# A change to a kernel

A Trainium2 kernel in raw Bass. Each change is traced through the code before it is run; then its result is given, and at the end why.

## The inputs

From the reference program:

~~~python
kernel_name = 'mk_adj_preln_d2_adj_r2_13f6dd'
~~~

The reference program's inputs, by name, type and shape:

~~~text
x: float32 [2048, 512]
adj: float32 [2048, 2048]
L0_gnn_adj_scaling_factor: float32 []
L0_gnn_weight: float32 [512, 512]
L0_gnn_wgt_alpha: float32 []
L0_gnn_act_alpha: float32 []
L0_gnn_act_alpha2: float32 []
~~~

## The kernel

This version passes the check below. Parts that the changes do not touch are left out, as marked.

~~~python
import numpy as np
import concourse.bass as bass
from concourse import mybir
from contextlib import ExitStack
P = 128
N = 2048
D = 512
T = N // P
KD = D // P
W = N // 2
B = W // P
UNITS = 2 * T
PAIR = 2 * N
RING = 6
EARLY = 6
ACT_LEVELS = 2 ** 4 - 1
WGT_LEVELS = 2 ** 3 - 1
SA = 256.0
SG = 256.0
SZ = 32.0
GROUPS = (0, 2, 6, 10, T)
LATE_GROUPS = (0, 13, 15, T)
MAGIC = 1.5 * 2.0 ** 23
EPS = 1e-5
ACT_COPIES = 4
def gnn_kernel(nc, x, adj, adj_scale, weight, wgt_alpha, act_alpha, act_alpha2, out):
    f32, f16 = mybir.dt.float32, mybir.dt.float16
    ALU, ACT = mybir.AluOpType, mybir.ActivationFunctionType
    ds = bass.ds
    ctx = ExitStack()
    with ctx:
        def sb(name, cols, dt=f32):
            return ctx.enter_context(nc.sbuf_tensor(name, [P, cols], dt))
        def pb(name, cols, dt=f32):
            return ctx.enter_context(nc.psum_tensor(name, [P, cols], dt))
        def sem(name):
            return ctx.enter_context(nc.semaphore(name))
        at = sb("at", T * PAIR, f16)
        feat = sb("feat", T * D)
# ... lines 40 to 45 left out
        tmp = sb("tmp", 2 * D)
# ... lines 47 to 49 left out
        mean_of = sb("mean_of", P)
# ... lines 51 to 57 left out
        mv3 = mv[:, :].rearrange("p (t two) -> p t two", two=2)
        pause = sb("pause", 1)
# ... lines 60 to 62 left out
        nt2 = sb("nt2", 2 * T)
        rowsum = sb("rowsum", UNITS)
        mask = sb("mask", T)
        rd = sb("rd", T)
        shift = sb("shift", T)
        cz = sb("cz", T)
        wstat = sb("wstat", 4)
        def late(tile, off, cols, dt):
            v = at[:, tile * PAIR + off:tile * PAIR + off + cols * (2 if dt == f32 else 1)]
            return v.bitcast(f32) if dt == f32 else v
        acc = late(15, 0, N, f32)
        w_raw = late(14, 0, KD * D, f32)
        w_int = late(13, 0, KD * D, f16)
        hq = [late(13, 2048 + 1024 * k, 2 * D, f16) for k in range(2)]
        xq = [late(12, 2048 * k, 2 * D, f32) for k in range(2)]
        sq = [late(11, 2048 * k, 2 * D, f32) for k in range(2)]
        hT = [late(10, 1024 * k, 2 * D, f16) for k in range(2)]
        ps_a = pb("ps_a", 2 * D)
        ps_b = pb("ps_b", 2 * D)
        ps_p = pb("ps_p", 2 * D)
        ps_h = pb("ps_h", D)
        ps_m = pb("ps_m", D)
        BANK = [ps_a[:, 0:D], ps_a[:, D:2 * D], ps_b[:, 0:D], ps_b[:, D:2 * D], ps_h[:, :], ps_m[:, :],
                ps_p[:, 0:D], ps_p[:, D:2 * D]]
        def turn_bank(u):
            return ps_a if u < EARLY or u % 2 == 0 else ps_b
        def turn_before(u):
            return u if u <= EARLY else u - 1
        hT_ps_bank = [ps_h[:, :].bitcast(f16), ps_m[:, :].bitcast(f16)]
        def sup_bank(t):
            return ps_b[:, (t % 2) * D:(t % 2 + 1) * D]
        def l0_bank(r):
            return ps_p[:, (r % 2) * D:(r % 2 + 1) * D]
        scal_in = sem("scal_in")
        w_in = [sem("w_in0"), sem("w_in1")]
        x_in = [sem(f"x_in{n}") for n in range(T // 2)]
        a_arr = [sem(f"a_arr{k}") for k in range(RING)]
        s_arr = [sem(f"s_arr{k}") for k in range(4)]
        x1_stored = [sem(f"x1_stored{t}") for t in range(T)]
        x1_back = [sem(f"x1_back{k}") for k in range(4)]
        out_stored = sem("out_stored")
        consts = sem("consts")
        chain = sem("chain")
# ... lines 106 to 122 left out
        sup_clamped = sem("sup_clamped")
        sq_ready = sem("sq_ready")
        turned = sem("turned")
        rs_done = sem("rs_done")
        athi = sem("athi")
        atlo = sem("atlo")
        acc_done = sem("acc_done")
        col_ps = sem("col_ps")
        prod_done = sem("prod_done")
        x1_ready = sem("x1_ready")
        gt_ready = sem("gt_ready")
        ghi = sem("ghi")
        g_ready = sem("g_ready")
        sum_ready = sem("sum_ready")
        shi = sem("shi")
        slo = sem("slo")
        half_used = sem("half_used")
        z_ps = sem("z_ps")
        zhi = sem("zhi")
# ... lines 142 to 144 left out
        block = ctx.enter_context(nc.Block())
        x_tiles = x.rearrange("(t p) d -> p t d", p=P)
        out_tiles = out.rearrange("(t p) d -> p t d", p=P)
        feat3 = feat[:, :].rearrange("p (t d) -> p t d", d=D)
        at4 = at[:, :].rearrange("p (r two i) -> p r two i", two=2, i=N)
        def unit_in(u):
            k = u % RING
            return a_in[:, k * W:(k + 1) * W] if k < 4 else splitf[:, (k - 4) * W:(k - 3) * W]
        SLOT = (2, 3, 0, 1)
        def sum_in(v):
            k = SLOT[v % 4]
            return a_in[:, k * W:(k + 1) * W]
        def used(v):
            return v - v // T + 1
        def part(k, lo):
            return split[:, (2 * k + lo) * W:(2 * k + lo + 1) * W]
        def at_half(r, lo, h):
            return at[:, r * PAIR + lo * N + h * W:r * PAIR + lo * N + (h + 1) * W]
        def at_block(r, lo, j):
            return at[:, ds(r * PAIR + lo * N + j * P, P)]
        def at_across(h, lo, j):
            return at4[:, B * h:B * (h + 1), lo, j * P:(j + 1) * P]
        def g_part(t, lo):
            return featp[:, ds(t * 2 * D + lo * D, D)]
        def z_part(j, lo):
            if j < B:
                return small[:, (2 * j + lo) * D:(2 * j + lo + 1) * D]
            return zp[:, (2 * (j - B) + lo) * D:(2 * (j - B) + lo + 1) * D]
        def arrivals(u):
            return 16 * (u // RING + 1)
        @block.sync
        def _(sp):
            for h in range(2):
                sp.dma_start(w_raw[:, 2 * h * D:2 * (h + 1) * D].rearrange("p (k d) -> p k d", d=D),
                             weight.rearrange("(k p) d -> p k d", p=P)[:, 2 * h:2 * h + 2, :]).then_inc(w_in[h], 16)
            for n in range(T // 2):
                sp.dma_start(feat3[:, 2 * n:2 * n + 2, :], x_tiles[:, 2 * n:2 * n + 2, :]).then_inc(x_in[n], 16)
            def rows(u):
                sp.dma_start(unit_in(u), adj[(u // 2) * P:(u // 2 + 1) * P, (u % 2) * W:(u % 2 + 1) * W])\
                  .then_inc(a_arr[u % RING], 16)
            def rows_again(u):
                sp.wait_ge(turned, u - RING + 1)
                sp.wait_ge(rs_done, u - RING + 1)
                sp.wait_ge(acc_done, u - RING + 1)
                rows(u)
            def store_x1(t):
                sp.wait_ge(x1_ready, t + 1)
                sp.dma_start(out_tiles[:, t:t + 1, :], feat3[:, t:t + 1, :]).then_inc(x1_stored[t], 16)
            def sums(v):
                h, j = v // T, v % T
                sp.dma_start(sum_in(v), adj[j * P:(j + 1) * P, h * W:(h + 1) * W]).then_inc(s_arr[v % 4], 16)
            def first_sums(v, last_user):
                sp.wait_ge(turned, last_user + 1)
                sp.wait_ge(rs_done, last_user + 1)
                sp.wait_ge(acc_done, last_user + 1)
                sums(v)
            for u in range(RING):
                rows(u)
            for u in range(RING, 2 * RING):
                rows_again(u)
            for r in range(10):
                rows_again(2 * r + 2 * RING)
                rows_again(2 * r + 2 * RING + 1)
                store_x1(r)
            first_sums(0, 26)
            first_sums(1, 27)
            store_x1(10)
            store_x1(11)
            first_sums(2, 30)
            first_sums(3, 31)
            store_x1(12)
            for v in range(4, UNITS):
                if v in (4, 5, 6):
                    store_x1(v + 9)
                sp.wait_ge(slo, v - 3)
                sums(v)
            sp.wait_ge(z_ps, 2 * B)
            for k in range(4):
                for t in range(4 * k, 4 * k + 4):
                    sp.wait_ge(x1_stored[t], 16)
                sp.dma_start(feat3[:, 4 * k:4 * k + 4, :], out_tiles[:, 4 * k:4 * k + 4, :]).then_inc(x1_back[k], 16)
            for t in range(T):
                sp.wait_ge(y_out, t + 1)
                sp.dma_start(out_tiles[:, t:t + 1, :], feat3[:, t:t + 1, :]).then_inc(out_stored, 16)
            sp.wait_ge(out_stored, 16 * T)
        @block.gpsimd
        def _(pool):
            nc.gpsimd.memset(mean_of[:, :], 1.0 / P).then_inc(consts, 1)
            nc.gpsimd.memset(ident32[:, :], 0.0).then_inc(consts, 1)
            pool.wait_ge(consts, 2)
            nc.gpsimd.affine_select(out=ident32[:, :], in_=ident32[:, :], compare_op=ALU.not_equal, fill=1.0,
                                    base=0, pattern=[[-1, P]], channel_multiplier=1).then_inc(consts, 1)
            pool.wait_ge(consts, 3)
            nc.gpsimd.tensor_copy(ident[:, :], ident32[:, :]).then_inc(consts, 1)
            def rows_out(n):
                pool.wait_ge(xq_ready, n + 1)
                if n >= 2:
                    pool.wait_ge(hT_ps, n - 1)
                nc.gpsimd.tensor_scalar(hq[n % 2], xq[n % 2], -MAGIC, 1.0, ALU.add, ALU.mult).then_inc(hq_ready, 1)
            def support_out(m):
                pool.wait_ge(sup_clamped, m + 1)
                nc.gpsimd.tensor_scalar(small[:, 2 * m * D:2 * (m + 1) * D], sq[m % 2], -MAGIC, 1.0,
                                        ALU.add, ALU.mult).then_inc(sq_ready, 1)
            def accumulate(u):
                half = acc[:, (u % 2) * W:(u % 2 + 1) * W]
                pool.wait_ge(a_arr[u % RING], arrivals(u))
                if u < 2:
                    nc.gpsimd.tensor_scalar(half, unit_in(u), 0.0, 1.0, ALU.add, ALU.mult).then_inc(acc_done, 1)
                else:
                    pool.wait_ge(acc_done, u - 1)
                    nc.gpsimd.tensor_tensor(half, half, unit_in(u), ALU.add).then_inc(acc_done, 1)
            for n in range(T // 2):
                rows_out(n)
                if n >= 3:
                    support_out(n - 3)
            for m in range(T // 2 - 3, T // 2):
                support_out(m)
            for u in range(UNITS):
                accumulate(u)
        @block.scalar
        def _(act):
            for n, v in enumerate((adj_scale, wgt_alpha, act_alpha, act_alpha2)):
                act.dma_start(scal[:, n:n + 1], v.partition_broadcast(P)).then_inc(scal_in, 16)
            def root(n, a, b):
                act.wait_ge(var_ready, n)
                nc.scalar.activation(nt1[:, a:b], var[:, a:b], ACT.Sqrt).then_inc(sd_ready, 1)
            def row_sum(u):
                act.wait_ge(a_arr[u % RING], arrivals(u))
                if u:
                    act.wait_ge(rs_done, u)
                nc.scalar.activation(junk, unit_in(u), ACT.Copy, accum_out=rowsum[:, u:u + 1]).then_inc(rs_done, 1)
            def hi_turned(u):
                act.wait_ge(turned, u + 1)
                nc.scalar.activation(at_half(u // 2, 0, u % 2), turn_bank(u)[:, :], ACT.Copy, scale=SA)\
                  .then_inc(athi, 1)
            def normalise(n):
                if 2 * n in GROUPS:
                    act.wait_ge(shift_ready, GROUPS.index(2 * n) + 1)
                if n >= 2:
                    act.wait_ge(hq_ready, n - 1)
                for t in (2 * n, 2 * n + 1):
                    last = nc.scalar.activation(xq[n % 2][:, (t % 2) * D:(t % 2 + 1) * D], feat[:, t * D:(t + 1) * D],
                                                ACT.Relu, bias=shift[:, t:t + 1], scale=rd[:, t:t + 1])
                last.then_inc(xn_ready, 1)
            def copy_transposes(m):
                act.wait_ge(hT_ps, m + 1)
                if m >= 2:
                    act.wait_ge(sup_ps, 2 * (m - 1))
                nc.scalar.activation(hT[m % 2], hT_ps_bank[m % 2], ACT.Copy).then_inc(hT_ready, 1)
            def scale_support(m):
                for t in (2 * m, 2 * m + 1):
                    act.wait_ge(sup_ps, t + 1)
                    if m >= 2:
                        act.wait_ge(sq_ready, m - 1)
                    nc.scalar.activation(sq[m % 2][:, (t % 2) * D:(t % 2 + 1) * D], sup_bank(t), ACT.Identity,
                                         bias=pos_magic, scale=c_sup).then_inc(sup_out, 1)
            def group_root(g):
                root(g + 1, GROUPS[g] + (g > 0), GROUPS[g + 1] + 1)
# ... lines 303 to 332 left out
            normalise(7)
            hi_turned(4)
            scale_support(5)
            hi_turned(5)
            scale_support(6)
            scale_support(7)
            for u in range(EARLY):
                row_sum(u)
            for u in range(EARLY, UNITS):
                row_sum(u)
                if u == UNITS - 2:
                    act.wait_ge(col_ps, 1)
                hi_turned(u)
            def late_root(g):
                root(5 + g, 0 if g == 0 else T + LATE_GROUPS[g], T + LATE_GROUPS[g + 1])
            def g_hi(t):
                act.wait_ge(x1_stored[t], 16)
                act.wait_ge(gt_ready, t + 1)
                nc.scalar.activation(g_part(t, 0), tmp[:, (t % 2) * D:(t % 2 + 1) * D], ACT.Relu).then_inc(ghi, 1)
            def sum_hi(v):
                act.wait_ge(sum_ready, v + 1)
                if v >= 2 and (v - 2) % T == T - 1:
                    act.wait_ge(z_ps, B * ((v - 2) // T + 1))
                elif v >= 2:
                    act.wait_ge(half_used, used(v - 2))
                nc.scalar.activation(part(v % 2, 0), sum_in(v), ACT.Copy).then_inc(shi, 1)
            def z_hi(t):
                act.wait_ge(z_ps, t + 1)
                nc.scalar.activation(z_part(t, 0), BANK[t % B], ACT.Copy, scale=cz[:, t:t + 1]).then_inc(zhi, 1)
            late_root(0)
            act.wait_ge(acc_done, UNITS)
            sum_hi(0)
            g_hi(0)
            sum_hi(1)
            g_hi(1)
            g_hi(2)
            late_root(1)
            for v in range(2, T):
                sum_hi(v)
                if v + 1 < T:
                    g_hi(v + 1)
                if v == 2:
                    late_root(2)
            sum_hi(T)
            sum_hi(T + 1)
            for t in range(B):
                z_hi(t)
            for v in range(T + 2, UNITS):
                sum_hi(v)
# ... lines 382 to 384 left out
        def _(dve):
            count = [0]
            def link(ins, fill=None):
                ins.then_inc(chain, 1)
                count[0] += 1
                if fill:
                    fill()
                dve.wait_ge(chain, count[0])
            def newton(n, a, b, fill=()):
                fill = list(fill) + [None] * (5 - len(fill))
                s = (lambda t: t[:, a:b])
                dve.wait_ge(sd_ready, n)
                link(nc.vector.reciprocal(s(inv), s(nt1)), fill[0])
                link(nc.vector.tensor_tensor(s(nt2), s(inv), s(inv), ALU.mult), fill[1])
                link(nc.vector.tensor_tensor(s(nt2), s(nt2), s(var), ALU.mult), fill[2])
                link(nc.vector.tensor_scalar(s(nt2), s(nt2), -0.5, 1.5, ALU.mult, ALU.add), fill[3])
                link(nc.vector.tensor_tensor(s(inv), s(inv), s(nt2), ALU.mult), fill[4])
            nc.vector.memset(pos_magic, MAGIC).then_inc(magic_set, 1)
            def stats(t):
                return st[:, 24 + 6 * (t % 4):30 + 6 * (t % 4)]
            def bn(t):
                if t % 2 == 0:
                    dve.wait_ge(x_in[t // 2], 16)
                return nc.vector.bn_stats(stats(t), feat[:, t * D:(t + 1) * D])
            def aggr(n, fill=None):
                for t in (2 * n, 2 * n + 1):
                    last = nc.vector.bn_aggr(mv[:, 2 * t:2 * t + 2], stats(t))
                link(last, fill)
            def group_var(a, b):
                nc.vector.tensor_scalar(var[:, a + 1:b + 1], mv3[:, a:b, 1], EPS, None, ALU.add).then_inc(var_ready, 1)
            def group_scale(n, a, b, fill=()):
                skip = 1 if a else 0
                newton(n, a + skip, b + 1, fill[:5])
                link(nc.vector.tensor_scalar(rd[:, a:b], inv[:, a + 1:b + 1], c_act, None, ALU.mult),
                     fill[5] if len(fill) > 5 else None)
                nc.vector.scalar_tensor_tensor(shift[:, a:b], mv3[:, a:b, 0], -1.0, rd[:, a:b],
                                               ALU.mult, ALU.mult).then_inc(shift_ready, 1)
            def quantise(n):
                dve.wait_ge(xn_ready, n + 1)
                nc.vector.tensor_scalar(xq[n % 2], xq[n % 2], float(ACT_LEVELS), MAGIC, ALU.min, ALU.add)\
                  .then_inc(xq_ready, 1)
            def copy_transposes(m):
                dve.wait_ge(hT_ps, m + 1)
                dve.wait_ge(sup_ps, 2 * (m - 1))
                nc.vector.tensor_copy(hT[m % 2], hT_ps_bank[m % 2]).then_inc(hT_moved, 1)
            def clip_support(m):
                dve.wait_ge(sup_out, 2 * m + 2)
                nc.vector.tensor_scalar(sq[m % 2], sq[m % 2], MAGIC, MAGIC + ACT_LEVELS, ALU.max, ALU.min)\
                  .then_inc(sup_clamped, 1)
            def round_weights(h):
                half = w_raw[:, 2 * h * D:2 * (h + 1) * D]
                dve.wait_ge(w_scaled, h + 1)
                return nc.vector.tensor_scalar(half, half, MAGIC, MAGIC + WGT_LEVELS, ALU.add, ALU.min)
            def weights_out(h):
                nc.vector.tensor_scalar(w_int[:, 2 * h * D:2 * (h + 1) * D], w_raw[:, 2 * h * D:2 * (h + 1) * D],
                                        MAGIC - WGT_LEVELS, -MAGIC, ALU.max, ALU.add).then_inc(w_ready, 1)
            def lo_turned(u):
                dve.wait_ge(athi, u + 1)
                nc.vector.scalar_tensor_tensor(at_half(u // 2, 1, u % 2), turn_bank(u)[:, :], SA,
                                               at_half(u // 2, 0, u % 2), ALU.mult, ALU.subtract).then_inc(atlo, 1)
            for k in range(KD):
                if k % 2 == 0:
                    dve.wait_ge(w_in[k // 2], 16)
                last = nc.vector.bn_stats(st[:, 6 * k:6 * k + 6], w_raw[:, k * D:(k + 1) * D])
            link(last)
            nc.vector.bn_aggr(wstat[:, 0:2], st[:, 0:6 * KD]).then_inc(wst_ready, 1)
            bn(0)
            dve.wait_ge(wst_ready, 1)
            dve.wait_ge(wst_ps, 1)
            link(nc.vector.tensor_tensor(wstat[:, 2:3], wstat[:, 0:1], ps_m[:, 0:1], ALU.subtract))
            nc.vector.scalar_tensor_tensor(wstat[:, 3:4], wstat[:, 2:3], wstat[:, 2:3], wstat[:, 1:2],
                                           ALU.mult, ALU.add).then_inc(wst_ready, 1)
            link(bn(1))
            aggr(0)
            dve.wait_ge(wst_ps, 2)
            nc.vector.tensor_scalar(var[:, 0:1], ps_m[:, 1:2], float(D * D) / float(D * D - 1), None, ALU.mult)
            group_var(GROUPS[0], GROUPS[1])
            dve.wait_ge(scal_in, 64)
            link(nc.vector.reciprocal(rec[:, :], scal[:, :]), lambda: bn(2))
            def scales():
                nc.vector.tensor_scalar(c_act, rec[:, 2:3], float(ACT_LEVELS), None, ALU.mult)
                nc.vector.tensor_scalar(c_sup, scal[:, 2:3], scal[:, 1:2], 1.0 / WGT_LEVELS, ALU.mult, ALU.mult)
                nc.vector.tensor_scalar(c_out, rec[:, 0:1], scal[:, 0:1], scal[:, 3:4], ALU.mult, ALU.mult)
            def more_scales():
                nc.vector.tensor_scalar(c_sup, c_sup, rec[:, 3:4], None, ALU.mult)
                nc.vector.tensor_scalar(c_out, c_out, 1.0 / (ACT_LEVELS * SA), None, ALU.mult)
            def weights_scale():
                nc.vector.tensor_scalar(c_wgt, inv[:, 0:1], rec[:, 1:2], float(WGT_LEVELS), ALU.mult, ALU.mult)
# ... lines 473 to 514 left out
            clip_support(7)
            def x1_tile(r):
                dve.wait_ge(prod_done, r + 1)
                xr = feat[:, r * D:(r + 1) * D]
                nc.vector.scalar_tensor_tensor(xr, l0_bank(r), c_out, xr, ALU.mult, ALU.add).then_inc(x1_ready, 1)
                dve.wait_ge(x1_ready, r + 1)
                link(nc.vector.bn_stats(stats(r), xr))
                nc.vector.bn_aggr(mv[:, 2 * r:2 * r + 2], stats(r))
            for r in range(12):
                lo_turned(2 * r + EARLY)
                x1_tile(r)
                lo_turned(2 * r + EARLY + 1)
            def late_var(g):
                a, b = LATE_GROUPS[g], LATE_GROUPS[g + 1]
                link(nc.vector.memset(pause[:, :], 0.0))
                nc.vector.tensor_scalar(var[:, T + a:T + b], mv3[:, a:b, 1], EPS, None, ALU.add).then_inc(var_ready, 1)
            def late_scale(g):
                a, b = LATE_GROUPS[g], LATE_GROUPS[g + 1]
                newton(5 + g, 0 if g == 0 else T + a, T + b)
                if g == 0:
                    link(nc.vector.tensor_tensor(inv[:, 0:T], inv[:, 0:T], mask[:, :], ALU.mult))
                    nc.vector.tensor_scalar(cz[:, :], inv[:, 0:T], 0.5 * SZ / (SA * SG), None, ALU.mult)
                link(nc.vector.scalar_tensor_tensor(rd[:, a:b], inv[:, T + a:T + b], SG, inv[:, a:b],
                                                    ALU.mult, ALU.mult))
            x1_tile(12)
            lo_turned(30)
            lo_turned(31)
            rs3 = rowsum[:, :].rearrange("p (t two) -> p t two", two=2)
            dve.wait_ge(rs_done, UNITS)
            dve.wait_ge(col_ps, 1)
            link(nc.vector.tensor_tensor(nt2[:, 0:T], rs3[:, :, 0], rs3[:, :, 1], ALU.add))
            link(nc.vector.tensor_scalar(nt2[:, 0:T], nt2[:, 0:T], 0.5, 1.0, ALU.mult, ALU.add))
            link(nc.vector.scalar_tensor_tensor(nt2[:, 0:T], ps_m[:, 0:T], 0.5 * P, nt2[:, 0:T],
                                                ALU.mult, ALU.add))
            link(nc.vector.tensor_scalar(mask[:, :], nt2[:, 0:T], 0.0, None, ALU.is_gt))
            nc.vector.tensor_scalar(var[:, 0:T], nt2[:, 0:T], 1e-30, None, ALU.max)
            late_var(0)
            late_scale(0)
            def g_tile(t):
                if t >= 2:
                    dve.wait_ge(g_ready, t - 1)
                nc.vector.tensor_scalar(tmp[:, (t % 2) * D:(t % 2 + 1) * D], feat[:, t * D:(t + 1) * D],
                                        mv3[:, t, 0:1], rd[:, t:t + 1], ALU.subtract, ALU.mult).then_inc(gt_ready, 1)
            def g_low(t):
                dve.wait_ge(ghi, t + 1)
                nc.vector.scalar_tensor_tensor(g_part(t, 1), tmp[:, (t % 2) * D:(t % 2 + 1) * D], 0.0, g_part(t, 0),
                                               ALU.max, ALU.subtract).then_inc(g_ready, 1)
            def sum_unit(v):
                h, j = v // T, v % T
                u = sum_in(v)
                u3 = u.rearrange("p (t i) -> p t i", i=P)
                dve.wait_ge(s_arr[v % 4], 16 * (v // 4 + 1))
                link(nc.vector.scalar_tensor_tensor(u3, u3, SA, at_across(h, 0, j), ALU.mult, ALU.add))
                last = nc.vector.tensor_tensor(u3, u3, at_across(h, 1, j), ALU.add)
                if j // B == h:
                    link(last)
                    diag = u[:, (j % B) * P:(j % B + 1) * P]
                    last = nc.vector.scalar_tensor_tensor(diag, ident[:, :], 2 * SA, diag, ALU.mult, ALU.add)
                last.then_inc(sum_ready, 1)
            def sum_lo(v):
                dve.wait_ge(shi, v + 1)
                nc.vector.tensor_tensor(part(v % 2, 1), sum_in(v), part(v % 2, 0), ALU.subtract).then_inc(slo, 1)
            def z_lo(t):
                dve.wait_ge(zhi, t + 1)
                nc.vector.scalar_tensor_tensor(z_part(t, 1), BANK[t % B], cz[:, t:t + 1], z_part(t, 0),
                                               ALU.mult, ALU.subtract).then_inc(z_ready, 1)
            sum_unit(0)
            g_tile(0)
            sum_lo(0)
            g_low(0)
            sum_unit(1)
            x1_tile(13)
            g_tile(1)
            sum_lo(1)
            g_low(1)
            sum_unit(2)
            g_tile(2)
            x1_tile(14)
            late_var(1)
            g_low(2)
            g_tile(3)
            x1_tile(15)
            late_var(2)
            sum_lo(2)
            g_low(3)
            late_scale(1)
            sum_unit(3)
            g_tile(4)
            sum_lo(3)
            g_low(4)
            late_scale(2)
            for v in range(4, T):
                sum_unit(v)
                if v + 1 < T:
                    g_tile(v + 1)
                sum_lo(v)
                if v + 1 < T:
                    g_low(v + 1)
            sum_unit(T)
            sum_unit(T + 1)
            sum_lo(T)
# ... lines 616 to 625 left out
            for t in range(T):
                dve.wait_ge(y_done, t + 1)
                dve.wait_ge(x1_back[t // 4], 16)
                xr = feat[:, t * D:(t + 1) * D]
                nc.vector.scalar_tensor_tensor(xr, BANK[t % 2], 1.0 / (SA * SZ), xr, ALU.mult, ALU.add)\
                  .then_inc(y_out, 1)
        @block.tensor
        def _(pe):
# ... lines 634 to 638 left out
            def keep_warm(products):
                for _ in range(products):
                    nc.tensor.matmul(ps_p[:, D:D + P], mean_of[:, :], mean_of[:, :], start=True, stop=True)
            def wait_copied(m):
                if m < ACT_COPIES:
                    pe.wait_ge(hT_ready, m + 1)
                else:
                    pe.wait_ge(hT_moved, m - ACT_COPIES + 1)
            def support(m):
                wait_copied(m)
                for t in (2 * m, 2 * m + 1):
                    if t >= 2:
                        pe.wait_ge(sup_out, t - 1)
                    for k in range(KD):
                        last = nc.tensor.matmul(sup_bank(t), hT[m % 2][:, ((t % 2) * KD + k) * P:((t % 2) * KD + k + 1) * P],
                                                w_int[:, k * D:(k + 1) * D], start=(k == 0), stop=(k == KD - 1))
                    last.then_inc(sup_ps, 1)
            def transpose_rows(n):
                pe.wait_ge(hq_ready, n + 1)
                if n == 1:
                    pe.wait_ge(c_wgt_ready, 1)
                if n >= 2:
                    wait_copied(n - 2)
                for k in range(2 * KD):
                    last = nc.tensor.transpose(hT_ps_bank[n % 2][:, k * P:(k + 1) * P], hq[n % 2][:, k * P:(k + 1) * P],
                                               ident[:, :])
                last.then_inc(hT_ps, 1)
            def turn(u):
                pe.wait_ge(a_arr[u % RING], arrivals(u))
                if turn_before(u):
                    pe.wait_ge(atlo, turn_before(u))
                if u == EARLY + 1:
                    pe.wait_ge(sup_out, T)
                for k in range(B):
                    last = nc.tensor.transpose(turn_bank(u)[:, k * P:(k + 1) * P], unit_in(u)[:, k * P:(k + 1) * P],
                                               ident32[:, :])
                last.then_inc(turned, 1)
            def layer0(r, js):
                if js[0] == 0:
                    if r >= 2:
                        pe.wait_ge(x1_ready, r - 1)
                    pe.wait_ge(atlo, 2 * r + 2)
                for j in js:
                    if r == 0 and j % 2 == 0:
                        pe.wait_ge(sq_ready, j // 2 + 1)
                    for lo in range(2):
                        last = nc.tensor.matmul(l0_bank(r), at_block(r, lo, j), small[:, j * D:(j + 1) * D],
                                                start=(j == 0 and lo == 0), stop=(j == T - 1 and lo == 1))
                if js[-1] == T - 1:
                    last.then_inc(prod_done, 1)
            keep_warm(26)
            transpose_rows(0)
            keep_warm(8)
            pe.wait_ge(w_ready, 2)
            support(0)
            transpose_rows(1)
# ... lines 695 to 726 left out
            turn(EARLY + 1)
            layer0(1, list(range(B, T)))
            for r in range(2, 14):
                turn(2 * r + EARLY - 2)
                layer0(r, list(range(B)))
                turn(2 * r + EARLY - 1)
                if r == 13:
                    pe.wait_ge(acc_done, UNITS)
                    for k in range(T):
                        last = nc.tensor.matmul(ps_m[:, k:k + 1], acc[:, k * P:(k + 1) * P], mean_of[:, 0:1],
                                                start=True, stop=True)
                    last.then_inc(col_ps, 1)
                layer0(r, list(range(B, T)))
            layer0(14, list(range(T)))
            layer0(15, list(range(T)))
            def second(h, first, k, j, v):
                pe.wait_ge(slo, v + 1)
                if h == 0:
                    pe.wait_ge(g_ready, j + 1)
                for t in range(B):
                    if first:
                        if h == 0:
                            if t == 0:
                                pe.wait_ge(atlo, UNITS)
                            if t >= 6:
                                pe.wait_ge(x1_ready, t + 9)
                        else:
                            pe.wait_ge(z_ready, t + 1)
                    for lo, g_lo in ((0, 0), (0, 1), (1, 0)):
                        last = nc.tensor.matmul(BANK[t], part(k, lo)[:, t * P:(t + 1) * P], g_part(j, g_lo),
                                                start=(first and lo + g_lo == 0), stop=False)
                last.then_inc(half_used, 1)
            def second_last(h, k, j, v):
                pe.wait_ge(slo, v + 1)
                if h == 0:
                    pe.wait_ge(g_ready, j + 1)
                for t in range(B):
                    for lo, g_lo in ((0, 0), (0, 1), (1, 0)):
                        last = nc.tensor.matmul(BANK[t], part(k, lo)[:, t * P:(t + 1) * P], g_part(j, g_lo),
                                                start=False, stop=(lo == 1))
                    last.then_inc(z_ps, 1)
            def sweep(h):
                v = T * h
                second(h, True, 0, 0, v)
                second(h, False, 1, 1, v + 1)
                with pe.Fori(1, T // 2 - 1) as c:
                    for k in range(2):
                        second(h, False, k, 2 * c + k, v + 2 * c + k)
                second(h, False, 0, T - 2, v + T - 2)
                second_last(h, 1, T - 1, v + T - 1)
# ... lines 777 to 796 left out
_INS = ["x", "adj", "L0_gnn_adj_scaling_factor", "L0_gnn_weight", "L0_gnn_wgt_alpha", "L0_gnn_act_alpha",
        "L0_gnn_act_alpha2"]
def kernel(**inputs):
# ... lines 800 to 803 left out
    for name in _INS:
# ... lines 805 to 808 left out
        args.append(nc.dram_tensor(f"in_{name}", a.shape, mybir.dt.from_np(a.dtype), kind="ExternalInput").ap())
    args.append(nc.dram_tensor("out_0", (N, D), mybir.dt.float32, kind="ExternalOutput").ap())
# ... lines 811 to 814 left out
~~~

## The check

Each version is built for the chip and then run in the instruction-level simulator with its race detector on. The run must end, and the outputs must be finite and agree with the reference within bounds. A version can fail by a data race, a semaphore race, a deadlock, NaN or inf, wrong values, a read of memory that it has not written, or a refusal by the build. The simulator fills memory that was never written with NaN and refuses most reads of bytes that still belong to an earlier tile.

## Change 1, to the kernel above

~~~diff
--- before.py
+++ after.py
@@ -13,6 +13,7 @@
 PAIR = 2 * N
 RING = 6
 EARLY = 6
+AHEAD = 14
 ACT_LEVELS = 2 ** 4 - 1
 WGT_LEVELS = 2 ** 3 - 1
 SA = 256.0
@@ -25,7 +26,7 @@
 ACT_COPIES = 4
 def gnn_kernel(nc, x, adj, adj_scale, weight, wgt_alpha, act_alpha, act_alpha2, out):
     f32, f16 = mybir.dt.float32, mybir.dt.float16
-    ALU, ACT = mybir.AluOpType, mybir.ActivationFunctionType
+    ALU, ACT, AXIS = mybir.AluOpType, mybir.ActivationFunctionType, mybir.AxisListType
     ds = bass.ds
     ctx = ExitStack()
     with ctx:
@@ -67,10 +68,12 @@
         shift = sb("shift", T)
         cz = sb("cz", T)
         wstat = sb("wstat", 4)
+        colp = sb("colp", UNITS * B)
+        late_shift = sb("late_shift", T)
+        cols = sb("cols", T)
         def late(tile, off, cols, dt):
             v = at[:, tile * PAIR + off:tile * PAIR + off + cols * (2 if dt == f32 else 1)]
             return v.bitcast(f32) if dt == f32 else v
-        acc = late(15, 0, N, f32)
         w_raw = late(14, 0, KD * D, f32)
         w_int = late(13, 0, KD * D, f16)
         hq = [late(13, 2048 + 1024 * k, 2 * D, f16) for k in range(2)]
@@ -92,11 +95,13 @@
         def sup_bank(t):
             return ps_b[:, (t % 2) * D:(t % 2 + 1) * D]
         def l0_bank(r):
+            if r >= 14:
+                return (ps_h, ps_m)[r - 14][:, :]
             return ps_p[:, (r % 2) * D:(r % 2 + 1) * D]
         scal_in = sem("scal_in")
         w_in = [sem("w_in0"), sem("w_in1")]
         x_in = [sem(f"x_in{n}") for n in range(T // 2)]
-        a_arr = [sem(f"a_arr{k}") for k in range(RING)]
+        a_arr = [sem(f"a_arr{k}") for k in range(AHEAD)]
         s_arr = [sem(f"s_arr{k}") for k in range(4)]
         x1_stored = [sem(f"x1_stored{t}") for t in range(T)]
         x1_back = [sem(f"x1_back{k}") for k in range(4)]
@@ -126,12 +131,11 @@
         rs_done = sem("rs_done")
         athi = sem("athi")
         atlo = sem("atlo")
-        acc_done = sem("acc_done")
-        col_ps = sem("col_ps")
         prod_done = sem("prod_done")
         x1_ready = sem("x1_ready")
         gt_ready = sem("gt_ready")
         ghi = sem("ghi")
+        late_ready = sem("late_ready")
         g_ready = sem("g_ready")
         sum_ready = sem("sum_ready")
         shi = sem("shi")
@@ -148,9 +152,15 @@
         feat3 = feat[:, :].rearrange("p (t d) -> p t d", d=D)
         at4 = at[:, :].rearrange("p (r two i) -> p r two i", two=2, i=N)
         def unit_in(u):
-            k = u % RING
+            if EARLY <= u < AHEAD:
+                tile = (15, 9, 8, 7)[(u - EARLY) // 2]
+                return late(tile, u % 2 * 2 * W, W, f32)
+            k = u % RING if u < EARLY else (u - AHEAD) % RING
             return a_in[:, k * W:(k + 1) * W] if k < 4 else splitf[:, (k - 4) * W:(k - 3) * W]
+        def before(u):
+            return u - AHEAD if u < AHEAD + RING else u - RING
         SLOT = (2, 3, 0, 1)
+        LAST_USER = [max(u for u in range(AHEAD, UNITS) if (u - AHEAD) % RING == k) for k in SLOT]
         def sum_in(v):
             k = SLOT[v % 4]
             return a_in[:, k * W:(k + 1) * W]
@@ -170,8 +180,10 @@
             if j < B:
                 return small[:, (2 * j + lo) * D:(2 * j + lo + 1) * D]
             return zp[:, (2 * (j - B) + lo) * D:(2 * (j - B) + lo + 1) * D]
+        def arr_sem(u):
+            return a_arr[u] if u < AHEAD else a_arr[(u - AHEAD) % RING]
         def arrivals(u):
-            return 16 * (u // RING + 1)
+            return 16 if u < AHEAD else 16 * ((u - AHEAD) // RING + 2)
         @block.sync
         def _(sp):
             for h in range(2):
@@ -181,11 +193,10 @@
                 sp.dma_start(feat3[:, 2 * n:2 * n + 2, :], x_tiles[:, 2 * n:2 * n + 2, :]).then_inc(x_in[n], 16)
             def rows(u):
                 sp.dma_start(unit_in(u), adj[(u // 2) * P:(u // 2 + 1) * P, (u % 2) * W:(u % 2 + 1) * W])\
-                  .then_inc(a_arr[u % RING], 16)
+                  .then_inc(arr_sem(u), 16)
             def rows_again(u):
-                sp.wait_ge(turned, u - RING + 1)
-                sp.wait_ge(rs_done, u - RING + 1)
-                sp.wait_ge(acc_done, u - RING + 1)
+                sp.wait_ge(turned, before(u) + 1)
+                sp.wait_ge(rs_done, before(u) + 1)
                 rows(u)
             def store_x1(t):
                 sp.wait_ge(x1_ready, t + 1)
@@ -196,22 +207,17 @@
             def first_sums(v, last_user):
                 sp.wait_ge(turned, last_user + 1)
                 sp.wait_ge(rs_done, last_user + 1)
-                sp.wait_ge(acc_done, last_user + 1)
                 sums(v)
-            for u in range(RING):
+            for u in range(AHEAD):
                 rows(u)
-            for u in range(RING, 2 * RING):
+            for u in range(AHEAD, UNITS):
                 rows_again(u)
-            for r in range(10):
-                rows_again(2 * r + 2 * RING)
-                rows_again(2 * r + 2 * RING + 1)
-                store_x1(r)
-            first_sums(0, 26)
-            first_sums(1, 27)
-            store_x1(10)
-            store_x1(11)
-            first_sums(2, 30)
-            first_sums(3, 31)
+                if u % 2 and u >= 17:
+                    store_x1((u - 17) // 2)
+            for t in range(8, 12):
+                store_x1(t)
+            for v in range(4):
+                first_sums(v, LAST_USER[v])
             store_x1(12)
             for v in range(4, UNITS):
                 if v in (4, 5, 6):
@@ -245,22 +251,12 @@
                 pool.wait_ge(sup_clamped, m + 1)
                 nc.gpsimd.tensor_scalar(small[:, 2 * m * D:2 * (m + 1) * D], sq[m % 2], -MAGIC, 1.0,
                                         ALU.add, ALU.mult).then_inc(sq_ready, 1)
-            def accumulate(u):
-                half = acc[:, (u % 2) * W:(u % 2 + 1) * W]
-                pool.wait_ge(a_arr[u % RING], arrivals(u))
-                if u < 2:
-                    nc.gpsimd.tensor_scalar(half, unit_in(u), 0.0, 1.0, ALU.add, ALU.mult).then_inc(acc_done, 1)
-                else:
-                    pool.wait_ge(acc_done, u - 1)
-                    nc.gpsimd.tensor_tensor(half, half, unit_in(u), ALU.add).then_inc(acc_done, 1)
             for n in range(T // 2):
                 rows_out(n)
                 if n >= 3:
                     support_out(n - 3)
             for m in range(T // 2 - 3, T // 2):
                 support_out(m)
-            for u in range(UNITS):
-                accumulate(u)
         @block.scalar
         def _(act):
             for n, v in enumerate((adj_scale, wgt_alpha, act_alpha, act_alpha2)):
@@ -269,7 +265,7 @@
                 act.wait_ge(var_ready, n)
                 nc.scalar.activation(nt1[:, a:b], var[:, a:b], ACT.Sqrt).then_inc(sd_ready, 1)
             def row_sum(u):
-                act.wait_ge(a_arr[u % RING], arrivals(u))
+                act.wait_ge(arr_sem(u), arrivals(u))
                 if u:
                     act.wait_ge(rs_done, u)
                 nc.scalar.activation(junk, unit_in(u), ACT.Copy, accum_out=rowsum[:, u:u + 1]).then_inc(rs_done, 1)
@@ -336,21 +332,29 @@
             hi_turned(5)
             scale_support(6)
             scale_support(7)
-            for u in range(EARLY):
-                row_sum(u)
             for u in range(EARLY, UNITS):
-                row_sum(u)
-                if u == UNITS - 2:
-                    act.wait_ge(col_ps, 1)
+                if u < 2 * EARLY:
+                    row_sum(2 * (u - EARLY))
+                    row_sum(2 * (u - EARLY) + 1)
+                else:
+                    row_sum(u)
                 hi_turned(u)
             def late_root(g):
                 root(5 + g, 0 if g == 0 else T + LATE_GROUPS[g], T + LATE_GROUPS[g + 1])
+            def g_tile(t):
+                act.wait_ge(late_ready, 1 + (t >= LATE_GROUPS[1]) + (t >= LATE_GROUPS[2]))
+                if t >= 2:
+                    act.wait_ge(g_ready, t - 1)
+                nc.scalar.activation(tmp[:, (t % 2) * D:(t % 2 + 1) * D], feat[:, t * D:(t + 1) * D], ACT.Relu,
+                                     bias=late_shift[:, t:t + 1], scale=rd[:, t:t + 1]).then_inc(gt_ready, 1)
             def g_hi(t):
                 act.wait_ge(x1_stored[t], 16)
                 act.wait_ge(gt_ready, t + 1)
-                nc.scalar.activation(g_part(t, 0), tmp[:, (t % 2) * D:(t % 2 + 1) * D], ACT.Relu).then_inc(ghi, 1)
+                nc.scalar.activation(g_part(t, 0), tmp[:, (t % 2) * D:(t % 2 + 1) * D], ACT.Copy).then_inc(ghi, 1)
             def sum_hi(v):
                 act.wait_ge(sum_ready, v + 1)
+                if v == 0:
+                    act.wait_ge(turned, UNITS)
                 if v >= 2 and (v - 2) % T == T - 1:
                     act.wait_ge(z_ps, B * ((v - 2) // T + 1))
                 elif v >= 2:
@@ -360,19 +364,22 @@
                 act.wait_ge(z_ps, t + 1)
                 nc.scalar.activation(z_part(t, 0), BANK[t % B], ACT.Copy, scale=cz[:, t:t + 1]).then_inc(zhi, 1)
             late_root(0)
-            act.wait_ge(acc_done, UNITS)
+            g_tile(0)
             sum_hi(0)
             g_hi(0)
+            g_tile(1)
             sum_hi(1)
             g_hi(1)
+            late_root(1)
+            g_tile(2)
             g_hi(2)
-            late_root(1)
+            late_root(2)
             for v in range(2, T):
+                if v + 1 < T:
+                    g_tile(v + 1)
                 sum_hi(v)
                 if v + 1 < T:
                     g_hi(v + 1)
-                if v == 2:
-                    late_root(2)
             sum_hi(T)
             sum_hi(T + 1)
             for t in range(B):
@@ -438,6 +445,13 @@
             def weights_out(h):
                 nc.vector.tensor_scalar(w_int[:, 2 * h * D:2 * (h + 1) * D], w_raw[:, 2 * h * D:2 * (h + 1) * D],
                                         MAGIC - WGT_LEVELS, -MAGIC, ALU.max, ALU.add).then_inc(w_ready, 1)
+            def column_sum(u):
+                dve.wait_ge(athi, u + 1)
+                nc.vector.tensor_reduce(colp[:, u * B:(u + 1) * B],
+                                        turn_bank(u)[:, :].rearrange("p (b i) -> p b i", i=P), AXIS.X, ALU.add)
+            def column_sum_late(u):
+                both = at4[:, u // 2, :, (u % 2) * W:(u % 2 + 1) * W].rearrange("p two (b i) -> p b two i", i=P)
+                nc.vector.tensor_reduce(colp[:, u * B:(u + 1) * B], both, AXIS.XY, ALU.add)
             def lo_turned(u):
                 dve.wait_ge(athi, u + 1)
                 nc.vector.scalar_tensor_tensor(at_half(u // 2, 1, u % 2), turn_bank(u)[:, :], SA,
@@ -521,8 +535,12 @@
                 link(nc.vector.bn_stats(stats(r), xr))
                 nc.vector.bn_aggr(mv[:, 2 * r:2 * r + 2], stats(r))
             for r in range(12):
+                column_sum(2 * r + EARLY)
                 lo_turned(2 * r + EARLY)
                 x1_tile(r)
+                if r < EARLY:
+                    column_sum_late(r)
+                column_sum(2 * r + EARLY + 1)
                 lo_turned(2 * r + EARLY + 1)
             def late_var(g):
                 a, b = LATE_GROUPS[g], LATE_GROUPS[g + 1]
@@ -536,29 +554,30 @@
                     nc.vector.tensor_scalar(cz[:, :], inv[:, 0:T], 0.5 * SZ / (SA * SG), None, ALU.mult)
                 link(nc.vector.scalar_tensor_tensor(rd[:, a:b], inv[:, T + a:T + b], SG, inv[:, a:b],
                                                     ALU.mult, ALU.mult))
+                nc.vector.scalar_tensor_tensor(late_shift[:, a:b], mv3[:, a:b, 0], -1.0, rd[:, a:b],
+                                               ALU.mult, ALU.mult).then_inc(late_ready, 1)
+            link(nc.vector.memset(pause[:, :], 0.0))
+            link(nc.vector.tensor_scalar(colp[:, 0:EARLY * B], colp[:, 0:EARLY * B], 1.0 / SA, None, ALU.mult))
+            column_sum(30)
+            lo_turned(30)
             x1_tile(12)
-            lo_turned(30)
+            column_sum(31)
             lo_turned(31)
             rs3 = rowsum[:, :].rearrange("p (t two) -> p t two", two=2)
+            link(nc.vector.memset(pause[:, :], 0.0))
+            nc.vector.tensor_reduce(cols[:, :], colp[:, :].rearrange("p (r t) -> p t r", t=T), AXIS.X, ALU.add)
             dve.wait_ge(rs_done, UNITS)
-            dve.wait_ge(col_ps, 1)
             link(nc.vector.tensor_tensor(nt2[:, 0:T], rs3[:, :, 0], rs3[:, :, 1], ALU.add))
+            link(nc.vector.tensor_tensor(nt2[:, 0:T], nt2[:, 0:T], cols[:, :], ALU.add))
             link(nc.vector.tensor_scalar(nt2[:, 0:T], nt2[:, 0:T], 0.5, 1.0, ALU.mult, ALU.add))
-            link(nc.vector.scalar_tensor_tensor(nt2[:, 0:T], ps_m[:, 0:T], 0.5 * P, nt2[:, 0:T],
-                                                ALU.mult, ALU.add))
             link(nc.vector.tensor_scalar(mask[:, :], nt2[:, 0:T], 0.0, None, ALU.is_gt))
             nc.vector.tensor_scalar(var[:, 0:T], nt2[:, 0:T], 1e-30, None, ALU.max)
             late_var(0)
             late_scale(0)
-            def g_tile(t):
-                if t >= 2:
-                    dve.wait_ge(g_ready, t - 1)
-                nc.vector.tensor_scalar(tmp[:, (t % 2) * D:(t % 2 + 1) * D], feat[:, t * D:(t + 1) * D],
-                                        mv3[:, t, 0:1], rd[:, t:t + 1], ALU.subtract, ALU.mult).then_inc(gt_ready, 1)
             def g_low(t):
                 dve.wait_ge(ghi, t + 1)
-                nc.vector.scalar_tensor_tensor(g_part(t, 1), tmp[:, (t % 2) * D:(t % 2 + 1) * D], 0.0, g_part(t, 0),
-                                               ALU.max, ALU.subtract).then_inc(g_ready, 1)
+                nc.vector.tensor_tensor(g_part(t, 1), tmp[:, (t % 2) * D:(t % 2 + 1) * D], g_part(t, 0),
+                                        ALU.subtract).then_inc(g_ready, 1)
             def sum_unit(v):
                 h, j = v // T, v % T
                 u = sum_in(v)
@@ -579,34 +598,24 @@
                 nc.vector.scalar_tensor_tensor(z_part(t, 1), BANK[t % B], cz[:, t:t + 1], z_part(t, 0),
                                                ALU.mult, ALU.subtract).then_inc(z_ready, 1)
             sum_unit(0)
-            g_tile(0)
+            x1_tile(13)
             sum_lo(0)
             g_low(0)
             sum_unit(1)
-            x1_tile(13)
-            g_tile(1)
+            x1_tile(14)
+            late_var(1)
             sum_lo(1)
             g_low(1)
+            late_scale(1)
             sum_unit(2)
-            g_tile(2)
-            x1_tile(14)
-            late_var(1)
-            g_low(2)
-            g_tile(3)
             x1_tile(15)
             late_var(2)
+            g_low(2)
+            late_scale(2)
             sum_lo(2)
             g_low(3)
-            late_scale(1)
-            sum_unit(3)
-            g_tile(4)
-            sum_lo(3)
-            g_low(4)
-            late_scale(2)
-            for v in range(4, T):
+            for v in range(3, T):
                 sum_unit(v)
-                if v + 1 < T:
-                    g_tile(v + 1)
                 sum_lo(v)
                 if v + 1 < T:
                     g_low(v + 1)
@@ -664,7 +673,7 @@
                                                ident[:, :])
                 last.then_inc(hT_ps, 1)
             def turn(u):
-                pe.wait_ge(a_arr[u % RING], arrivals(u))
+                pe.wait_ge(arr_sem(u), arrivals(u))
                 if turn_before(u):
                     pe.wait_ge(atlo, turn_before(u))
                 if u == EARLY + 1:
@@ -675,7 +684,7 @@
                 last.then_inc(turned, 1)
             def layer0(r, js):
                 if js[0] == 0:
-                    if r >= 2:
+                    if 2 <= r < 14:
                         pe.wait_ge(x1_ready, r - 1)
                     pe.wait_ge(atlo, 2 * r + 2)
                 for j in js:
@@ -730,12 +739,6 @@
                 turn(2 * r + EARLY - 2)
                 layer0(r, list(range(B)))
                 turn(2 * r + EARLY - 1)
-                if r == 13:
-                    pe.wait_ge(acc_done, UNITS)
-                    for k in range(T):
-                        last = nc.tensor.matmul(ps_m[:, k:k + 1], acc[:, k * P:(k + 1) * P], mean_of[:, 0:1],
-                                                start=True, stop=True)
-                    last.then_inc(col_ps, 1)
                 layer0(r, list(range(B, T)))
             layer0(14, list(range(T)))
             layer0(15, list(range(T)))
@@ -748,8 +751,8 @@
                         if h == 0:
                             if t == 0:
                                 pe.wait_ge(atlo, UNITS)
-                            if t >= 6:
-                                pe.wait_ge(x1_ready, t + 9)
+                            if t >= 4:
+                                pe.wait_ge(x1_ready, (15, 16, 13, 14)[t - 4])
                         else:
                             pe.wait_ge(z_ready, t + 1)
                     for lo, g_lo in ((0, 0), (0, 1), (1, 0)):
~~~

### Trace

1. Hunks in diff order.
 - AHEAD = 14 and AXIS are new. New SBUF: `colp` 256, `late_shift` 16 and `cols` 16 fp32 columns. `acc` (tile 15 of `at`) goes.
 - `l0_bank` 14/15 become ps_h/ps_m. `a_arr` has 14 entries. `acc_done` and `col_ps` go; `late_ready` comes.
 - `unit_in`, `before`, `LAST_USER`, `arr_sem` and `arrivals` give new input slots and counts; the SP order of loads and stores changes.
 - Pool loses `accumulate`. ACT reorders `row_sum`, gains `g_tile`, and `sum_hi(0)` waits on `turned`.
 - DVE gains `column_sum` and `column_sum_late`; x1_tile(12) to (15), late_var and late_scale move; g_low becomes a subtract.
 - PE: `layer0` and `second` waits change; the column-sum matmuls go.

2. Slots. Units 0..5 use ring slots 0..5. Units 6,7 go to tile 15, 8,9 to tile 9, 10,11 to tile 8, 12,13 to tile 7, at offset 0 or 2048 fp16, each 2048 fp16 long, which fills a tile of 4096 exactly. Unit 14 uses slot 0 again, unit 19 slot 5, unit 20 slot 0. `before(14)`=0, `before(19)`=5, `before(20)`=14, `before(31)`=25 (slot 5 both). The other printed `late` views use tiles 10..14, so the early loads touch none of them.

3. Can `hi_turned` overwrite a unit still being read? Tile 7 is first written by hi_turned(14), at fp16 0..1023, over unit 12. It waits `turned` 15, so turn(12) and turn(13) are done. On ACT it follows row_sum(14), which waits `rs_done` 14, so sums 0..13 are done. lo_turned(14) writes from 2048, over unit 13, after `athi` 15. Tile 8 (units 10,11) is written from hi_turned(16), tile 9 from 18, tile 15 from 30, while row_sum(11) sits before hi_turned(11). Every overlay is read before it is rewritten.

4. Arrival counts. a_arr[0] gets unit 0 (16), 14 (32), 20 (48), 26 (64); `arrivals(14)`=16*(0+2)=32, `arrivals(26)`=64. a_arr[6..13] get 16 once. Unit 14's load is issued after `turned` 1 and `rs_done` 1, so both waits for 16 have been met before the next increment; only one load per semaphore is in flight. No other increment can meet these waits.

5. Ring reuse by `sums`. LAST_USER for slots 2,3,0,1 is 28,29,26,27. first_sums(0) waits `turned` 29 and `rs_done` 29. Slots 4,5 lie in `splitf`, last used by units 30,31; sum_hi(0) writes `split` after the new `turned` 32 wait, and `late_root(0)` needs var_ready 5, which DVE gives after `rs_done` 32. The dropped acc_done waits guarded only Pool's reads, and Pool no longer reads these units.

6. Does SP block itself? After u=17 it waits x1_ready 1: layer0(0) and lo_turned(6) need units already loaded. After u=17+2r it wants x1_ready r+1, with units up to 17+2r in, while x1_tile(r) on DVE comes before lo_turned(2r+7). u=31 gives store 7; stores 8..11 follow with all units loaded. v=4 wants x1_tile(13), which follows sum_unit(0), whose load is already issued; likewise 14 after sum_unit(1) and 15 after sum_unit(2). SP advances.

7. x1_tile(12) behind lo_turned(30). lo_turned(30) needs turn(30), which needs atlo 29 and is issued after layer0(12). layer0(12) waits x1_ready 11 and layer0(13) x1_ready 12, both from the r loop. No PE wait up to turn(31) needs x1_tile(12), so no cycle forms.

8. Tail interleave. ACT: late_root(0), g_tile(0), sum_hi(0), g_hi(0), g_tile(1), sum_hi(1), g_hi(1), late_root(1), g_tile(2), g_hi(2), late_root(2), g_tile(3), sum_hi(2), g_hi(3). DVE: late_scale(0) meets late_root(0); sum_lo(0), g_low(0), sum_lo(1), g_low(1) follow their ACT partners; late_var(1) precedes late_root(1), and late_scale(1) follows it. g_low(2) needs g_tile(2), which needs g_ready 1. late_scale(2) needs late_root(2), after g_hi(2). sum_hi(2) needs half_used 1, where PE wants x1_ready 16: x1_tile(15) precedes g_low(2). g_tile(4) wants g_ready 3, already given by g_low(2). The chain runs through.

9. PSUM. Rows 14,15 go to ps_h and ps_m, freed by the transpose copies that `wait_copied` covers and by the early ps_m readers long before. In `second`, t=4 (ps_h) waits x1_ready 15, t=5 (ps_m) 16, t=6 (ps_p low, row 12) 13, t=7 (row 13) 14: a match. Banks 0..3 wait atlo 32.

10. Does `column_sum(u)` share a bank with ACT or PE? It waits athi u+1, so the ACT read is finished. It has no increment, but lo_turned(u) follows it on DVE, a strict FIFO by the Trainium skill; turn(u+2) waits atlo u+1, which lo_turned(u) raises. The next unit's turn uses the other pair of banks.

11. Values of the sums. ps[p, kP+i] holds adj[rP+i, hW+kP+p]; summing i gives a column sum at colp index 16r+8h+k, so "(r t) -> t r" over r yields cols[p,t]. Units 0..5 come from at hi+lo, scaled by SA; colp[0:48] is multiplied by 1/SA. All 256 columns are written: 0..5 by `column_sum_late`, 6..29 in the loop, 30,31 after. `link(memset)` stands before the scale and before the reduction. nt2 = 0.5*(row+col)+1, as before. The output is fp32, with one PSUM or SBUF input, so the operands fit VectorE.

12. RAW of `at` in column_sum_late(0): x1_tile's link completes after lo_turned(0..5), which are earlier on DVE. `cols` is used by the second linked add, after the first link has completed behind the reduction.

13. g on ACT: Relu(rd*x - mean*rd), with rd nonnegative, equals the old max(0,(x-mean)*rd). late_ready 1/2/3 covers t<13, 13..14, 15, matching LATE_GROUPS; tmp reuse waits g_ready t-1. g_hi waits gt_ready and x1_stored before it overwrites feat.

14. Space: at 131072, feat 32768, a_in 16384, split 8192, small 16384, tmp 4096 bytes plus small tensors; growth is 1152 bytes. The remaining declarations are left out, so the total cannot be closed; room is tight against about 208 KiB, a residual risk for the build.

15. Weighing: no fault found. The riskiest access is the early load into tiles 7, 8, 9 and 15, closed by `act.wait_ge(turned, u + 1)` together with the `rs_done` waits in row_sum. The forecast is a pass, with SBUF space as the remaining doubt.

Verdict before the run: it passes the check (chance of passing: 84 in 100).

### Result

The version passed the check. It also gave the right result on a Trainium2 chip.

## Why change 1 passed

A near version failed with a data race:

~~~text
PsumBankConflict: PSUM bank conflict (core 0): Activation READ(ps_a) and the earlier DVE READ(ps_a) both use PSUM bank 0, partitions 0-31, and nothing orders them: the earlier instruction is DVE instruction #112 and engine Activation is only synchronized with DVE instructions through #111.
Prior Instruction I-1022 : DVE TensorReduce wait:S[turned]>=7 out=[dt.float32@colp_set+48:[[256, 128], [1, 8]]] in=[dt.float32@ps_a_set:[[1024, 128], [128, 8], [1, 128]]] op=AluOpType.add axis=AxisListType.X 
[cut]
~~~

From that version to this one:

~~~diff
--- before.py
+++ after.py
@@ -447,5 +447,5 @@
                                         MAGIC - WGT_LEVELS, -MAGIC, ALU.max, ALU.add).then_inc(w_ready, 1)
             def column_sum(u):
-                dve.wait_ge(turned, u + 1)
+                dve.wait_ge(athi, u + 1)
                 nc.vector.tensor_reduce(colp[:, u * B:(u + 1) * B],
                                         turn_bank(u)[:, :].rearrange("p (b i) -> p b i", i=P), AXIS.X, ALU.add)
~~~

The place that the near version broke is `column_sum`, a new DVE read of the bank that ACT's `hi_turned` reads as well. `hi_turned(u)` starts on `turned` u + 1. `column_sum(u)` starts on `dve.wait_ge(athi, u + 1)`, and `athi` is raised by `hi_turned(u)` itself, so the ACT read is over first. The other end is closed too: `lo_turned(u)` follows on DVE's strict FIFO and raises `atlo`, and `turn(u + 2)`, the next writer of that bank, waits `atlo` u + 1.

The near version waited `turned` instead. Its message shows `wait:S[turned]>=7` and output at `colp_set+48`, which is `column_sum(6)`. The Activation READ of ps_a is not named further; it is likely `hi_turned(6)`, released by the same `turned` count. Nothing then ordered the two reads, and the message says ACT was synchronized with DVE only through #111, while the reduction is #112.

The deciding rule is that two engines may not touch one PSUM bank and quadrant unordered, reads included. The message applies it, and the Trainium skill's "PSUM — Partial Sum Buffer" agrees: a ScalarE read against a VectorE read raised the collision on every measured execute. The near version on a chip: not run.

The trace in hindsight. The forecast was right. Step 10 decided it: it asked whether `column_sum(u)` shares a bank with ACT or PE, and closed it with the `athi` wait and the `atlo` chain, which is the pair of reads the near version broke.



Step 14 rested on left-out declarations, and the result settles that doubt: the build found space. Step 9 was in part a guess about ps_h and ps_m, since some PE lines are left out; the pass found no conflict there. Step 15 called the early loads into tiles 7, 8, 9 and 15 the riskiest access, but the near run shows that the bank shared by `column_sum` and `hi_turned` was a risk too.

To carry over. When a change adds a second engine's read of a PSUM bank, check that it waits on the first reader's completion and not merely on the writer's, because two reads of one bank and quadrant also collide.
